# A change to a kernel

A Trainium2 kernel in Tile for eight cores. Each change is traced through the code before it is run; then its result is given, and at the end why.

## The inputs

From the reference program:

~~~python
kernel_name = 'mk_flamingo_gated_d2_seqx_r8_8b016d'
~~~

The reference program's inputs, by name, type and shape, before any split over the cores:

~~~text
x: bfloat16 [32, 128, 128]
ctx_1024: bfloat16 [32, 77, 128]
g_xattn: bfloat16 [2]
g_ffn: bfloat16 [2]
L0_xattn_Wq: bfloat16 [128, 512]
L0_xattn_Wk: bfloat16 [128, 512]
L0_xattn_Wv: bfloat16 [128, 512]
L0_xattn_Wo: bfloat16 [512, 128]
L0_xattn_bo: bfloat16 [128]
L0_ffn_Wr: bfloat16 [8, 128]
L0_ffn_br: bfloat16 [8]
L0_ffn_Wl1: bfloat16 [8, 128, 512]
L0_ffn_bl1: bfloat16 [8, 512]
L0_ffn_Wl2: bfloat16 [8, 256, 128]
L0_ffn_bl2: bfloat16 [8, 128]
L0_ffn_biases_N: bfloat16 [8]
L1_xattn_Wq: bfloat16 [128, 128]
L1_xattn_bq: bfloat16 [128]
L1_xattn_Wk: bfloat16 [128, 128]
L1_xattn_bk: bfloat16 [128]
L1_xattn_Wv: bfloat16 [128, 128]
L1_xattn_bv: bfloat16 [128]
L1_xattn_Wo: bfloat16 [128, 128]
L1_xattn_bo: bfloat16 [128]
L1_ffn_router_w: bfloat16 [8, 128]
L1_ffn_w1: bfloat16 [8, 128, 256]
L1_ffn_w2: bfloat16 [8, 256, 128]
~~~

## The kernel

This version passes the check below. Parts that the changes do not touch are left out, as marked.

~~~python
import concourse.bass as bass
import concourse.tile as tile
from concourse import mybir
from concourse.masks import make_identity
BF = mybir.dt.bfloat16
F32 = mybir.dt.float32
ALU = mybir.AluOpType
ACT = mybir.ActivationFunctionType
AX = mybir.AxisListType
ET = mybir.EngineType
CORES = ("core_a", "core_b", "hbm")
NB = 4
NK = 77
D = 128
EPS = 1e-5
SC0 = 0.125
SC1 = 1.0 / (8.0 ** 0.5)
ASIDE = (2, 5, 7)
BYPE = {(1, 0): 4, (1, 1): 0, (3, 0): 4, (3, 1): 4}
def input_shard_spec():
    return {"x": (CORES, None, None), "ctx_1024": (CORES, None, None)}
class Plan:
    HOP, SAME, BANKS, LOOK = 190, 70, 8, 150
    def __init__(self):
        self.items, self.at = [], {}
    def add(self, name, eng, cost, fn, deps=(), take=0, give=(), after=(), bonus=0):
        engs = eng if isinstance(eng, dict) else {eng: cost}
        it = dict(name=name, engs=engs, fn=fn, deps=list(deps), take=take, give=list(give), after=list(after),
                  bonus=bonus, n=len(self.items))
        assert name not in self.at, name
        self.items.append(it)
        self.at[name] = it
    def order(self):
        items, at = self.items, self.at
        users = {it["name"]: [] for it in items}
        for it in items:
            it["need"] = set(it["deps"]) | set(it["after"])
            for d in it["need"]:
                users[d].append(it)
        left = {it["name"]: len(users[it["name"]]) for it in items}
        way, stack = {}, [it for it in items if not users[it["name"]]]
        while stack:
            it = stack.pop()
            nm = it["name"]
            way[nm] = max([way[u["name"]] for u in users[nm]], default=0) + min(it["engs"].values()) + 150 + it["bonus"]
            for d in it["need"]:
                left[d] -= 1
                if left[d] == 0:
                    stack.append(at[d])
        givers = {}
        for it in items:
            for b in it["give"]:
                givers[b] = givers.get(b, 0) + 1
        free_at = [0.0] * self.BANKS
        banks_end = {}
        clock, done, todo, out = {}, {}, list(items), []
        while todo:
            cand = []
            for it in todo:
                if any(d not in done for d in it["need"]) or it["take"] > len(free_at):
                    continue
                for e, c in it["engs"].items():
                    t = clock.get(e, 0.0)
                    for d in it["deps"]:
                        f, fe = done[d]
                        t = max(t, f + (self.SAME if fe == e else self.HOP))
                    for d in it["after"]:
                        t = max(t, done[d][0])
                    if it["take"]:
                        t = max(t, sorted(free_at)[it["take"] - 1] + self.HOP)
                    cand.append((t, c - min(it["engs"].values()), -way[it["name"]], it["n"], it, e, c))
            assert cand, [it["name"] for it in todo][:10]
            first = min(cand, key=lambda k: (k[0] + k[1], k[2], k[3]))
            near = [k for k in cand if k[5] == first[5] and k[0] + k[1] <= first[0] + first[1] + self.LOOK]
            t, _, _, _, it, e, c = min(near, key=lambda k: (k[2], k[3]))
            todo.remove(it)
            clock[e] = t + c
            done[it["name"]] = (t + c, e)
            if it["take"]:
                free_at.sort()
                del free_at[: it["take"]]
            for b in it["give"]:
                givers[b] -= 1
                banks_end[b] = max(banks_end.get(b, 0.0), t + c)
                if givers[b] == 0:
                    free_at.append(banks_end[b])
            out.append((t, len(out), it, e))
        self.end = max(f for f, _ in done.values())
        self.done = done
        out.sort(key=lambda o: (o[0], o[1]))
        return [(it, e, t) for t, _, it, e in out]
def kernel(tc, ins, outs):
    nc = tc.nc
    out = outs[0][:]
    ins = {k: v[:] for k, v in ins.items()}
    from contextlib import ExitStack
    with ExitStack() as es:
        const = es.enter_context(tc.tile_pool(name="const", bufs=1))
        psum = es.enter_context(tc.tile_pool(name="psum", bufs=8, space=bass.MemoryType.PSUM))
        dram = es.enter_context(tc.tile_pool(name="dram", bufs=1, space=bass.MemoryType.DRAM))
        body(tc, nc, const, psum, dram, out, ins, es)
def body(tc, nc, const, psum, dram, out, ins, es):
    V, S, G, T = nc.vector, nc.scalar, nc.gpsimd, nc.tensor
    ENG = {"dve": V, "act": S, "pool": G}
    P = Plan()
    R = {}
    def label(name):
        return "_".join(str(n) for n in name) if isinstance(name, tuple) else name
    def sb(name, shape, dtype=BF, turn=None):
        assert name not in R, name
        kw = {} if turn is None else dict(tag=turn[0], bufs=turn[1])
        R[name] = const.tile(shape, dtype, name=label(name), **kw)
        return R[name]
    def turn(user, i, n):
        return [user] if i >= n else []
    def bank(name, dtype=F32):
        R[name] = psum.tile([128, 512 if dtype == F32 else 1024], dtype, name=label(name), tag="ps")
        return R[name]
    def mm(o, l, r, first, last=True):
        T.matmul(o, l, r, start=first, stop=last, skip_group_check=True)
    def cast(e, o, i):
        if e == "act":
            S.activation(o, i, ACT.Copy)
        else:
            ENG[e].tensor_copy(o, i)
    def evac(n, bf=False):
        return {"act": n / 1.2 + 53, "dve": n / (1.92 if bf else 0.96) + 66}
    es.enter_context(tc.manual_schedule(engines={ET.PE, ET.Activation, ET.DVE, ET.Pool}))
    dma = {"n": 0, "x": 0.0, "end": []}
    def load(name, shape, src, runs=512, part=None, q=None):
        t = R[name] if part is not None else sb(name, shape)
        dst = t[:] if part is None else part(t)
        (q or nc.sync).dma_start(out=dst, in_=src)
        size = 2
        for s in dst.shape:
            size *= s
        issue = 450 + 370 * dma["n"]
        if len(dma["end"]) >= 8:
            issue = max(issue, dma["end"][-8] + 50, dma.get("last", 0))
        dma["last"] = issue + 370
        dma["n"] += 1
        dma["x"] = max(issue + 1000, dma["x"]) + size / 340.0 * (1 if runs >= 512 else 2)
        dma["end"].append(dma["x"] + 950)
        key = ("ld", name) if ("ld", name) not in P.at else ("ld", name, dma["n"])
        P.add(key, ("q", dma["n"]), dma["end"][-1], lambda: None)
        return key
    xr = ins["x"].rearrange("b t d -> t b d")
    x_bf = sb("x", [128, NB, D])
    LX = [load("x", None, xr[:, 0:2], 256, lambda t: t[:, 0:2])]
    load("ctx", [NK, NB, D], ins["ctx_1024"].rearrange("b t d -> t b d"), 256, q=nc.scalar)
    LX.append(load("x", None, xr[:, 2:4], 256, lambda t: t[:, 2:4]))
    load("wk0", [128, 512], ins["L0_xattn_Wk"])
    load("wq0", [128, 512], ins["L0_xattn_Wq"])
    load("wv0", [128, 512], ins["L0_xattn_Wv"])
    g4 = sb("g4", [128, 4])
    LG = [
        load("g4", None, ins["g_xattn"].unsqueeze(0).broadcast_to([128, 2]), 512, lambda t: t[:, 0:2]),
        load("g4", None, ins["g_ffn"].unsqueeze(0).broadcast_to([128, 2]), 512, lambda t: t[:, 2:4]),
    ]
    load("bo0r", [128, D], ins["L0_xattn_bo"].unsqueeze(0).broadcast_to([128, D]), 256)
    load("wo0", [128, 4, D], ins["L0_xattn_Wo"].rearrange("(c p) d -> p c d", p=128), 256)
    for i in range(2):
        load(("wl1", i), [128, 4, 512], ins["L0_ffn_Wl1"][4 * i : 4 * i + 4].rearrange("n d h -> d n h"))
    load("wr0", [8, D], ins["L0_ffn_Wr"])
    load("br0", [128, 8], ins["L0_ffn_br"].unsqueeze(0).broadcast_to([128, 8]))
    load("wr1", [8, D], ins["L1_ffn_router_w"])
# ... lines 167 to 173 left out
    LBR = [
# ... lines 175 to 205 left out
    wq1 = sb("wq1", [128, 2, 8, 16])
# ... lines 207 to 211 left out
    tg = sb("tg", [128, 4], F32)
    htg = sb("htg", [128, 4], F32)
    bo0 = sb("bo0", [128, D], F32)
    bo1 = sb("bo1", [128, D], F32)
    wrT = sb("wrT", [128, 2, 8], F32)
    for g in range(2):
        for l in range(4):
            sb(("mv", l, g), [128, 2, 2], F32)
            sb(("rstd", l, g), [128, 2], F32)
            sb(("xn", l, g), [128, 2, D])
        V.memset(R["xn", 1, g][:, :, 127:128], 1.0)
        for n in ("x1", "x2", "x2b", "x3"):
            sb((n, g), [128, 256], F32)
    y = sb("y", [128, 2, 256])
    for b in range(NB):
        sb(("xb", b), [128, D], F32)
    def halves(t):
        return [t[:, 0:128], t[:, 128:256]]
    def ln(l, g, src, dep):
        wide = l % 2 == 1
        mv, rs, xn = R["mv", l, g], R["rstd", l, g], R["xn", l, g]
        w = 127 if l == 1 else 128
        for i in range(2):
            def stats(e, i=i):
                V.bn_stats(sb(("bn", l, g, i), [128, 6], F32)[:], src[i])
            P.add(("bn", l, g, i), "dve", 202, stats, [dep[i]])
            def aggr(e, i=i):
                V.bn_aggr(mv[:, i], R["bn", l, g, i][:])
            P.add(("st", l, g, i), "dve", 75, aggr, [("bn", l, g, i)])
        def rstd(e):
            ve = sb(("ve", l, g), [128, 2], F32)
            G.tensor_scalar(ve[:], mv[:, :, 1], EPS, None, ALU.add)
            G.tensor_tensor(rs[:], ve[:], mhalf[:, 0:2], ALU.pow)
        P.add(("rstd", l, g), "pool", 950, rstd, [("st", l, g, 0), ("st", l, g, 1)])
        for i in range(2):
            def app(e, i=i):
                ENG[e].tensor_scalar(
                    xn[:, i, 0:w], src[i][:, 0:w], mv[:, i, 0:1], rs[:, i : i + 1], ALU.subtract, ALU.mult
                )
            P.add(("app", l, g, i), {"dve": 256 if l else 223, "pool": 750}, 0, app, [("rstd", l, g)])
        def tr(e):
            ps = bank(("xnT_ps", l, g), BF)
            for i in range(2):
                T.transpose(ps[:, i * 128 : (i + 1) * 128], xn[:, i], ident[:])
        P.add(("tr", l, g), "pe", 130, tr, [("app", l, g, 0), ("app", l, g, 1)], take=1)
        def cp(e):
            t = sb(("xnT", l, g), [128, 256])
            cast(e, t[:], R["xnT_ps", l, g][:, 0:256])
        P.add(("xnT", l, g), evac(256, True), 0, cp, [("tr", l, g)], give=[("xnT_ps", l, g)])
        if wide:
            def trf(e):
                ps = bank(("xT_ps", l, g))
                for i in range(2):
                    T.transpose(ps[:, i * 128 : (i + 1) * 128], src[i], ident_f[:])
            P.add(("trf", l, g), "pe", 440, trf, dep, take=1)
            def cpf(e):
                t = sb(("xT", l, g), [128, 256], F32)
                cast(e, t[:], R["xT_ps", l, g][:, 0:256])
            P.add(("xT", l, g), evac(256), 0, cpf, [("trf", l, g)], give=[("xT_ps", l, g)])
            router(l, g)
    def router(l, g):
# ... lines 273 to 275 left out
        def t(s, w=8):
            return sb(k("_" + s), [128, 2, w], F32)
        def wide8(ap):
            return ap.unsqueeze(1).broadcast_to([128, 2, 8])
        def r_mm(e):
            ps = bank(k("ps"))
            for i in range(2):
                mm(ps[:, i * 8 : i * 8 + 8], R["xT", l, g][:, i * 128 : (i + 1) * 128], wrT[:, lw], i == 0)
        P.add(k("mm"), "pe", 60, r_mm, [("xT", l, g), "wrT"], take=1)
        def pv():
            return R[k("ps")][:, 0:16].rearrange("p (i n) -> p i n", i=2)
        if lw == 0:
            def r_r(e):
                V.tensor_tensor(t("r")[:], pv(), rs[:].unsqueeze(2).broadcast_to([128, 2, 8]), ALU.mult)
            P.add(k("r"), "dve", 85, r_r, [k("mm"), ("rstd", l, g)], give=[k("ps")])
            def r_z(e):
                V.tensor_tensor(t("z")[:], R[k("_r")][:], wide8(R["bz"][:]), ALU.add)
            P.add(k("z"), "dve", 85, r_z, [k("r"), "bz"])
            def r_s(e):
                V.tensor_tensor(t("s")[:], R[k("_r")][:], wide8(R["br0"][:]), ALU.add)
            P.add(k("s"), "dve", 85, r_s, [k("r"), ("ld", "br0")])
        else:
            def r_z(e):
                V.tensor_copy(t("z")[:], pv())
            P.add(k("z"), "dve", 85, r_z, [k("mm")], give=[k("ps")])
        def r_m8(e):
            m8 = t("m8")
            for i in range(2):
                V.max(m8[:, i], R[k("_z")][:, i])
        P.add(k("m8"), "dve", 160, r_m8, [k("z")])
        def r_mk(e):
            V.tensor_tensor(t("mk")[:], R[k("_z")][:], R[k("_m8")][:, :, 1:2].broadcast_to([128, 2, 8]), ALU.is_ge)
        P.add(k("mk"), "dve", 85, r_mk, [k("m8")])
        if lw == 0:
            def r_ms(e):
                V.tensor_tensor(t("ms")[:], R[k("_mk")][:], R[k("_s")][:], ALU.mult)
            P.add(k("ms"), "dve", 85, r_ms, [k("mk"), k("s")])
            def r_sum(e):
                V.tensor_reduce(t("sum", 1)[:], R[k("_ms")][:], AX.X, ALU.add)
            P.add(k("sum"), "dve", 85, r_sum, [k("ms")])
        else:
            def r_sum(e):
                V.tensor_tensor(t("sum", 1)[:], R[k("_m8")][:, :, 0:1], R[k("_m8")][:, :, 1:2], ALU.add)
            P.add(k("sum"), "dve", 75, r_sum, [k("m8")])
        sk = "_s" if lw == 0 else "_z"
        def r_d(e):
            V.scalar_tensor_tensor(
                t("d")[:], R[k("_sum")][:].broadcast_to([128, 2, 8]), -0.5, R[k(sk)][:], ALU.mult, ALU.add
            )
        P.add(k("d"), "dve", 85, r_d, [k("sum")])
        def r_th(e):
            th = t("th")
            if lw == 0:
                S.activation(th[:], R[k("_d")][:], ACT.Tanh)
            else:
                for i in range(2):
                    S.activation(th[:, i], R[k("_d")][:, i], ACT.Tanh, scale=rs[:, i : i + 1])
        P.add(k("th"), "act", 320 if lw else 107, r_th, [k("d"), ("rstd", l, g)])
        def r_ew(e):
            V.scalar_tensor_tensor(t("ew")[:], R[k("_th")][:], 1.0, R[k("_mk")][:], ALU.add, ALU.mult)
        P.add(k("ew"), "dve", 85, r_ew, [k("th"), k("mk")])
        def r_tr(e):
            ps = bank(k("ewps"))
            for i in range(2):
                T.transpose(ps[:8, i * 128 : (i + 1) * 128], R[k("_ew")][:, i], ident_f[:])
        P.add(k("tr"), "pe", 430, r_tr, [k("ew")], take=1)
        def r_ewT(e):
            ewT = sb(("ewT", l, g), [8, 256])
            cast(e, ewT[:], R[k("ewps")][:8, 0:256])
        P.add(("ewT", l, g), evac(256), 0, r_ewT, [k("tr")], give=[k("ewps")])
        def r_out(e):
            scratch = dram.tile([8, 256], BF, name=f"ew_hbm{l}{g}")
            R["hbm", l, g] = scratch
            nc.sync.dma_start(out=scratch[:], in_=R["ewT", l, g][:])
            n0 = BYPE[l, g]
            ewB = sb(("ewB", l, g), [128, 8, 256], turn=("ewB", 3))
            nc.sync.dma_start(
                out=ewB[:, n0:8].rearrange("p n t -> p (n t)"),
                in_=scratch[n0:8].rearrange("n t -> (n t)").unsqueeze(0).broadcast_to([128, (8 - n0) * 256]),
            )
        P.add(("ewB", l, g), ("ewq", l, g), 5500, r_out, [("ewT", l, g)])
        for n in range(0, BYPE[l, g], 2):
            def bcast(e, n=n):
                ps = bank(("ewps", l, g, n))
                for i in range(2):
                    mm(ps[:, i * 256 : (i + 1) * 256], sel[:, n + i], R["ewT", l, g][:], i == 0)
            P.add(("ewb", l, g, n), "pe", 230, bcast, [("ewT", l, g)], take=1)
    def c_tr(e):
        ps = bank("ctxT_ps", BF)
        for b in range(NB):
            T.transpose(ps[:, b * 78 : b * 78 + NK], R["ctx"][:, b, :], ident[:NK, :NK])
    P.add("c_tr", "pe", 250, c_tr, [("ld", "ctx")], take=1)
    def c_T(e):
        ctxT = sb("ctxT", [128, NB * NK])
        cast(
            e, ctxT[:].rearrange("p (b k) -> p b k", b=NB),
            R["ctxT_ps"][:, : NB * 78].rearrange("p (b k) -> p b k", b=NB)[:, :, :NK],
        )
    P.add("ctxT", evac(308, True), 0, c_T, ["c_tr"], give=["ctxT_ps"])
    for c in range(4):
        def k0(e, c=c):
            mm(bank(("k0ps", c))[:, : NB * NK], R["wk0"][:, c * 128 : (c + 1) * 128], R["ctxT"][:], True)
        P.add(("k0", c), "pe", 150, k0, ["ctxT", ("ld", "wk0")], take=1)
        def k0e(e, c=c):
            cast(e, sb(("kT0", c), [128, NB * NK])[:], R["k0ps", c][:, : NB * NK])
        P.add(("kT0", c), evac(308), 0, k0e, [("k0", c)], give=[("k0ps", c)])
    for g in range(2):
        ln(0, g, [x_bf[:, 2 * g], x_bf[:, 2 * g + 1]], [LX[g], LX[g]])
        for h in range(2):
            def q0(e, g=g, h=h):
                ps = bank(("q0ps", g, h))
                for i in range(2):
                    c = 2 * h + i
                    mm(ps[:, i * 256 : (i + 1) * 256], R["wq0"][:, c * 128 : (c + 1) * 128], R["xnT", 0, g][:], i == 0)
            P.add(("q0", g, h), "pe", 230, q0, [("xnT", 0, g), ("ld", "wq0")], take=1)
            def q0e(e, g=g, h=h):
                cast(e, sb(("qT0", g, h), [128, 512])[:], R["q0ps", g, h][:])
            P.add(("qT0", g, h), evac(512), 0, q0e, [("q0", g, h)], give=[("q0ps", g, h)])
    for b in range(NB):
        def mv0(e, b=b):
            mm(bank(("v0ps", b))[:NK, :], R["ctxT"][:, b * NK : (b + 1) * NK], R["wv0"][:], True)
        P.add(("v0m", b), "pe", 230, mv0, ["ctxT", ("ld", "wv0")], take=1)
        def mv0e(e, b=b):
            cast(e, v0[b][:, :, 0:64], R["v0ps", b][:NK].rearrange("p (h d) -> p h d", h=8))
        P.add(("v0", b), evac(512), 0, mv0e, [("v0m", b)], give=[("v0ps", b)])
    def gates(e):
        S.activation(tg[:], g4[:], ACT.Tanh)
    P.add("tg", "act", 100, gates, LG)
    def gates2(e):
        V.tensor_scalar(htg[:], tg[:], 0.5, None, ALU.mult)
        V.tensor_scalar(bo0[:], R["bo0r"][:], tg[:, 0:1], None, ALU.mult)
    P.add("bo0", "dve", 270, gates2, ["tg", ("ld", "bo0r")])
    def gates3(e):
        V.tensor_scalar(bo1[:], R["bo1r"][:], tg[:, 1:2], None, ALU.mult)
    P.add("bo1", "dve", 200, gates3, ["tg", ("ld", "bo1r")])
    for b in range(NB):
        def xb(e, b=b):
            G.tensor_tensor(R["xb", b][:], x_bf[:, b], bo0[:], ALU.add)
        P.add(("xb", b), "pool", 381, xb, ["bo0", LX[b // 2]])
    for n in range(8):
        def wl(e, n=n):
            mm(bank(("wlps", n))[:], cm[:], R["wl1", n // 4][:, n % 4], True)
        P.add(("wl", n), "pe", 230, wl, [("ld", ("wl1", n // 4))], take=1)
        def wle(e, n=n):
            cast(e, wl1t[0:127, n, :], R["wlps", n][0:127, :])
        P.add(("wl1t", n), evac(512), 0, wle, [("wl", n)], give=[("wlps", n)])
    def wr(e):
        for n in ("wr0", "wr1"):
            m = sb(n + "m", [8, 1], F32)
            c = sb(n + "c", [8, D], F32)
            V.tensor_reduce(m[:], R[n][:], AX.X, ALU.add)
            V.tensor_scalar(m[:], m[:], 1.0 / D, None, ALU.mult)
            V.tensor_scalar(c[:], R[n][:], m[:], None, ALU.subtract)
        V.tensor_tensor(sb("bz", [128, 8], F32)[:], R["br0"][:], R["bN0"][:], ALU.add)
    P.add("wrc", "dve", 1200, wr, [("ld", "wr0"), ("ld", "br0"), ("ld", "wr1"), ("ld", "bN0")])
    P.add("bz", "dve", 0, lambda e: None, ["wrc"])
    def wrt(e):
        ps = bank("wr_ps")
        T.transpose(ps[:, 0:8], R["wr0c"][:], ident_f[:8, :8])
        T.transpose(ps[:, 8:16], R["wr1c"][:], ident_f[:8, :8])
    P.add("wrtr", "pe", 120, wrt, ["wrc"], take=1)
    def wre(e):
        V.tensor_copy(wrT[:], R["wr_ps"][:, 0:16].rearrange("p (t n) -> p t n", t=2))
    P.add("wrT", "dve", 81, wre, ["wrtr"], give=["wr_ps"])
    def z1(e):
        V.tensor_reduce(msk[:], ident[:].rearrange("p (t s r) -> p s t r", t=2, s=4), AX.XY, ALU.add)
    P.add("msk", "dve", 202, z1, [])
    def z1b(e):
        for t in (wq1, wk1, bra):
            G.memset(t[:], 0.0)
        G.memset(bra[:, 1, :, :, 8:9], 1.0)
    P.add("z1", "pool", 1000, z1b, [])
    def z2(e):
        for t in mE:
            G.memset(t[:], 0.0)
    P.add("z2", "pool", 1080, z2, ["z1"])
    def z3(e):
        G.tensor_copy(wq1[:, :, :, 0:8], R["wq1r"][:].rearrange("p (B h d) -> p B h d", B=2, h=8))
    P.add("z3", "pool", 230, z3, ["z1", ("ld", "wq1r")])
    def z4(e):
        G.tensor_copy(wk1[:, :, :, 0:8], R["wk1r"][:].rearrange("p (B h d) -> p B h d", B=2, h=8))
    P.add("z4", "pool", 230, z4, ["z1", ("ld", "wk1r")])
    def z5(e):
        G.tensor_copy(
            bra[:, :, :, :, 0:8].rearrange("p t B h d -> p (t B) h d"),
            R["brow"][:].rearrange("p t (B h d) -> p (t B) h d", B=2, h=8),
        )
    P.add("z5", "pool", 340, z5, ["z1"] + LBR)
    def bc(e):
        ps = bank("bcps")
        for t in range(2):
            for B in range(2):
                mm(ps[:, 2 * t + B : 2 * t + B + 1], bra[:, t, B].rearrange("p h d -> p (h d)"), one1[:], t + B == 0)
    P.add("bc", "pe", 150, bc, ["z5"], take=1)
    def bce(e):
        V.tensor_copy(sb("bcol", [128, 4], F32)[:], R["bcps"][:, 0:4])
    P.add("bcol", "dve", 80, bce, ["bc"], give=["bcps"])
    k1 = sb("k1", [128, 2, NB * NK])
    for B in range(2):
        def k1m(e, B=B):
            mm(bank(("k1ps", B))[:, : NB * NK], wk1[:, B].rearrange("p h d -> p (h d)"), R["ctxT"][:], True)
        P.add(("k1m", B), "pe", 150, k1m, ["z4", "ctxT"], take=1)
        def k1e(e, B=B):
            bias = R["bcol"][:, 2 + B : 3 + B]
            if e == "act":
                S.activation(k1[:, B], R["k1ps", B][:, : NB * NK], ACT.Identity, bias=bias)
            else:
                V.tensor_scalar(k1[:, B], R["k1ps", B][:, : NB * NK], bias, None, ALU.add)
        P.add(("k1", B), {"act": 400, "dve": 400}, 0, k1e, [("k1m", B), "bcol"], give=[("k1ps", B)])
    for p in range(4):
        def kqf(e, p=p):
            t = sb(("kq", p), [128, 2, NB * NK])
            if e == "act":
                S.activation(t[:], k1[:], ACT.Copy, scale=msk[:, p : p + 1])
            else:
                V.tensor_scalar(t[:], k1[:], msk[:, p : p + 1], None, ALU.mult)
        P.add(("kq", p), {"dve": 300, "act": 690}, 0, kqf, [("k1", 0), ("k1", 1), "msk"])
    KQ = [("kq", p) for p in range(4)]
    def v1m(e):
        ps = bank("v1ps")
        for b in range(NB):
            mm(ps[:NK, b * 128 : (b + 1) * 128], R["ctxT"][:, b * NK : (b + 1) * NK], R["wv1"][:], b == 0)
    P.add("v1m", "pe", 230, v1m, ["ctxT", ("ld", "wv1")], take=1)
    def v1e(e):
        V.tensor_tensor(
            v1[:, :, :, 0:8], R["v1ps"][:NK, :].rearrange("p (b h d) -> p b h d", b=4, h=16),
            R["bv1"][:].rearrange("p (h d) -> p h d", h=16).unsqueeze(1).broadcast_to([NK, NB, 16, 8]), ALU.add,
        )
    P.add("v1", "dve", 600, v1e, ["v1m", ("ld", "bv1")], give=["v1ps"])
    EXP0 = [("exp0", b, t) for b in range(NB) for t in range(2)]
    for b in range(NB):
        g = b // 2
        def q0_(c, b=b, g=g):
            return R["qT0", g, c // 2][:, (c % 2) * 256 + (b % 2) * 128 : (c % 2) * 256 + (b % 2 + 1) * 128]
        ks = slice(b * NK, (b + 1) * NK)
        def s0(e, b=b, ks=ks, q0_=q0_):
            sp = [bank(("s0ps", b, t)) for t in range(2)]
            for c in range(4):
                for t in range(2):
                    r = slice(64 * t, 64 * t + 64)
                    mm(sp[t][:, c * NK : (c + 1) * NK], q0_(c)[r], R["kT0", c][r, ks], c == 0)
        P.add(("s0", b), "pe", 350, s0, [("qT0", g, 0), ("qT0", g, 1)] + [("kT0", c) for c in range(4)], take=2)
        for t in range(2):
            def mx(e, b=b, t=t):
                V.tensor_reduce(
                    sb(("m0", b, t), [128, 4])[:], R["s0ps", b, t][:, : 4 * NK].rearrange("p (c k) -> p c k", c=4),
                    AX.X, ALU.max, negate=True,
                )
            P.add(("m0", b, t), "dve", 385, mx, [("s0", b)], give=[("s0ps", b, t)])
        def qk(e, b=b, ks=ks, q0_=q0_):
            st = [bank(("st0ps", b, t)) for t in range(2)]
            for c in range(4):
                for t in range(2):
                    r = slice(64 * t, 64 * t + 64)
                    mm(st[t][:NK, c * 128 : (c + 1) * 128], R["kT0", c][r, ks], q0_(c)[r], c == 0, False)
        P.add(("qk0", b), "pe", 430, qk, [("m0", b, 0)], take=2)
        for t in range(2):
            def m0m(e, b=b, t=t):
                for c in range(4):
                    mm(
                        R["st0ps", b, t][:NK, c * 128 : (c + 1) * 128],
                        R["m0", b, t][:, c : c + 1].broadcast_to([128, NK]), ident[:], False,
                    )
            P.add(("m0m", b, t), "pe", 240, m0m, [("qk0", b), ("m0", b, t)])
            def ex(e, b=b, t=t):
                pT = sb(("pT0", b, t), [NK, 4, 128], turn=("pT0", 7))
                S.activation(pT[:].rearrange("p c q -> p (c q)"), R["st0ps", b, t][:NK], ACT.Exp, scale=SC0)
            P.add(("exp0", b, t), "act", 478, ex, [("m0m", b, t)], give=[("st0ps", b, t)], after=turn(("pv0", b - 3, t), b, 3))
            def pv(e, b=b, t=t):
                op = bank(("o0ps", b, t))
                for c in range(4):
                    mm(op[:, c * 65 : (c + 1) * 65], R["pT0", b, t][:, c], v0[b][:, 2 * c + t], c == 0)
            P.add(("pv0", b, t), "pe", 130, pv, [("exp0", b, t), ("v0", b)], take=1)
            def rcp(e, b=b, t=t):
                ov = R["o0ps", b, t][:, :260].rearrange("p (c e) -> p c e", c=4)
                V.reciprocal(sb(("rc0", b, t), [128, 4, 1], F32)[:], ov[:, :, 64:65])
            P.add(("rc0", b, t), "dve", 95, rcp, [("pv0", b, t)])
            def on(e, b=b, t=t):
                if ("o0", b) not in R:
                    sb(("o0", b), [128, 4, 2, 64])
                ov = R["o0ps", b, t][:, :260].rearrange("p (c e) -> p c e", c=4)
                rc = R["rc0", b, t]
                V.tensor_tensor(R["o0", b][:, :, t], ov[:, :, 0:64], rc[:].broadcast_to([128, 4, 64]), ALU.mult)
            P.add(("o0", b, t), "dve", 340, on, [("rc0", b, t)], give=[("o0ps", b, t)])
        def ot(e, b=b):
            tp = bank(("oT0ps", b), BF)
            for c in range(4):
                T.transpose(
                    tp[:, c * 128 : (c + 1) * 128], R["o0", b][:, c].rearrange("p t d -> p (t d)"), ident[:]
                )
        P.add(("ot0", b), "pe", 230, ot, [("o0", b, 0), ("o0", b, 1)], take=1)
        def ote(e, b=b):
            cast(e, sb(("oT0", b), [128, 512])[:], R["oT0ps", b][:, :512])
        P.add(("oT0", b), evac(512, True), 0, ote, [("ot0", b)], give=[("oT0ps", b)])
        def y0(e, b=b):
            yp = bank(("y0ps", b))
            for c in range(4):
                mm(yp[:, 0:128], R["oT0", b][:, c * 128 : (c + 1) * 128], R["wo0"][:, c], c == 0, c == 3)
        P.add(("y0", b), "pe", 230, y0, [("oT0", b), ("ld", "wo0")], take=1)
        def x1f(e, b=b, g=g):
            V.scalar_tensor_tensor(
                halves(R["x1", g])[b % 2], R["y0ps", b][:, 0:128], tg[:, 0:1], R["xb", b][:], ALU.mult, ALU.add
            )
        P.add(("x1", b), "dve", 263, x1f, [("y0", b), ("xb", b)], give=[("y0ps", b)])
    for g in range(2):
        ln(1, g, halves(R["x1", g]), [("x1", 2 * g), ("x1", 2 * g + 1)])
    def experts_y(l, j, w, wname, bias, hdep):
        g, n = j // 8, j % 8
        def ym(e):
            if n == 0:
                yp = bank(("yps", l, g))
                if bias:
                    for i in range(2):
                        mm(
                            yp[:, i * 128 : (i + 1) * 128], R["ewT", l, g][:, i * 128 : (i + 1) * 128], R["bl2"][:],
                            i == 0, False,
                        )
            yp = R["yps", l, g]
            h = R["h", l, j]
            for i in range(2):
                for c in range(2):
                    mm(
                        yp[:, i * 128 : (i + 1) * 128], h[:, c * 256 + i * 128 : c * 256 + (i + 1) * 128], R[w][:, n, c],
                        not bias and n == 0 and c == 0 and i == 0, n == 7 and c == 1,
                    )
        deps = [hdep, ("ld", w)]
        if bias:
            deps += [("ewT", l, g), ("ld", "bl2")]
        P.add(
            ("y", l, j), "pe", 230, ym, deps, take=1 if n == 0 else 0,
            after=[("y", l, j - 1)] if n else [],
        )
    SILU = [("silu", j) for j in range(16)]
    def table(name, func, after):
        def f(e):
            S.activation(sb(("table", name), [1, 1], F32)[:], warm[:], func)
        P.add(("table", name), "act", 1380, f, [], after=after)
        return [("table", name)]
    SILU_ON = table("silu", ACT.Silu, EXP0)
    for j in range(16):
# ... lines 616 to 618 left out
            def xs(e, j=j, g=g, n=n, pe=pe):
                t = sb(("xs", j), [128, 2, 256])
                w = R["ewps", 1, g, n][:].rearrange("p (n t) -> p n t", n=2) if pe else R["ewB", 1, g][:, n : n + 2]
                ENG[e].tensor_tensor(
                    t[:], w, R["xnT", 1, g][:].unsqueeze(1).broadcast_to([128, 2, 256]), ALU.mult
                )
# ... lines 625 to 628 left out
        def am(e, j=j, g=g, n=n):
            ap_ = bank(("aps", j))
            for c in range(2):
                mm(ap_[:, c * 256 : (c + 1) * 256], wl1t[:, n, c * 128 : (c + 1) * 128], R["xnT", 1, g][:], c == 0)
        P.add(("a", j), "pe", 230, am, [("xnT", 1, g), ("wl1t", n), LB1], take=1, after=EXP0[-1:] + turn(("silu", j - 3), j, 3))
        def si(e, j=j):
            S.activation(sb(("silu", j), [128, 512], turn=("silu", 9))[:], R["aps", j][:], ACT.Silu)
        P.add(("silu", j), "act", 478, si, [("a", j)], give=[("aps", j)], after=SILU_ON + turn(("h", 1, j - 8), j, 8))
        def bm(e, j=j, n=n):
            bp = bank(("bps", j))
            xs_ = R["xs", j // 2 * 2][:, j % 2]
            for c in range(2):
                mm(bp[:, c * 256 : (c + 1) * 256], wl1t[:, n, 256 + c * 128 : 256 + (c + 1) * 128], xs_, c == 0)
# ... lines 642 to 644 left out
            def be(e, j=j):
                cast(e, sb(("bsb", j), [128, 512], turn=("bsb", 4))[:], R["bps", j][:])
            P.add(("bsb", j), "act", 478, be, [("b", j)], give=[("bps", j)])
        def hf(e, j=j, aside=aside):
            ENG[e].tensor_tensor(
                sb(("h", 1, j), [128, 512], turn=("h1", 7))[:], R["bsb" if aside else "bps", j][:], R["silu", j][:],
                ALU.mult,
            )
        if aside:
            P.add(("h", 1, j), {"dve": 335, "pool": 1107}, 0, hf, [("bsb", j), ("silu", j)], after=turn(("y", 1, j - 6), j, 6))
        else:
            P.add(
                ("h", 1, j), "dve", 598, hf, [("b", j), ("silu", j)], give=[("bps", j)],
                after=turn(("y", 1, j - 6), j, 6),
            )
        experts_y(1, j, "wl2", "wl2", True, ("h", 1, j))
    for g in range(2):
        def x2f(e, g=g):
            V.scalar_tensor_tensor(
                R["x2", g][:], R["yps", 1, g][:, 0:256], htg[:, 2:3], R["x1", g][:], ALU.mult, ALU.add
            )
        P.add(("x2", g), "dve", 396, x2f, [("y", 1, 8 * g + 7)], give=[("yps", 1, g)])
        ln(2, g, halves(R["x2", g]), [("x2", g)] * 2)
        for i in range(2):
            def x2bf(e, g=g, i=i):
                G.tensor_tensor(halves(R["x2b", g])[i], halves(R["x2", g])[i], bo1[:], ALU.add)
            P.add(("x2b", g, i), "pool", 381, x2bf, [("x2", g), "bo1"], after=[("rstd", 2, g)])
    EXP1 = [("exp1", u, t) for u in range(8) for t in range(2)]
    EXP1_ON = table("exp", ACT.Exp, SILU)
    for g in range(2):
        def q1m(e, g=g):
            ps = bank(("q1ps", g))
            for B in range(2):
                mm(ps[:, B * 256 : (B + 1) * 256], wq1[:, B].rearrange("p h d -> p (h d)"), R["xnT", 2, g][:], B == 0)
        P.add(("q1m", g), "pe", 230, q1m, [("xnT", 2, g), "z3"], take=1)
        for B in range(2):
            def q1e(e, g=g, B=B):
                q = sb(("q1", g, B), [128, 256])
                src, bias = R["q1ps", g][:, B * 256 : (B + 1) * 256], R["bcol"][:, B : B + 1]
                if e == "act":
                    S.activation(q[:], src, ACT.Identity, bias=bias)
                else:
                    V.tensor_scalar(q[:], src, bias, None, ALU.add)
            P.add(("q1", g, B), {"act": 360, "dve": 350}, 0, q1e, [("q1m", g), "bcol"], give=[("q1ps", g)])
    for u in range(8):
        b, B = u // 2, u % 2
        g = b // 2
        qs = slice((b % 2) * 128, (b % 2 + 1) * 128)
        ks = slice(b * NK, (b + 1) * NK)
        def s1(e, u=u, g=g, B=B, qs=qs, ks=ks):
            sp = [bank(("s1ps", u, t)) for t in range(2)]
            for p in range(4):
                for t in range(2):
                    r = slice(64 * t, 64 * t + 64)
                    mm(sp[t][:, p * NK : (p + 1) * NK], R["q1", g, B][r, qs], R["kq", p][r, B, ks], p == 0)
        P.add(("s1", u), "pe", 350, s1, [("q1", g, B)] + KQ, take=2)
        for t in range(2):
            def mx1(e, u=u, t=t):
                V.tensor_reduce(
                    mE[u][:, 4 * t : 4 * t + 4, 8], R["s1ps", u, t][:, : 4 * NK].rearrange("p (s k) -> p s k", s=4),
                    AX.X, ALU.max, negate=True,
                )
            P.add(("m1", u, t), "dve", 385, mx1, [("s1", u), "z2"], give=[("s1ps", u, t)])
        def mt(e, u=u, g=g, B=B, qs=qs):
            mp = bank(("mTps", u))[:, 0:128]
            mm(mp, wq1[:, B].rearrange("p h d -> p (h d)"), R["xnT", 2, g][:, qs], True, False)
            mm(mp, mE[u][:].rearrange("p h d -> p (h d)"), ident[:], False)
        P.add(("mT", u), "pe", 130, mt, [("m1", u, 0), ("m1", u, 1)], take=1)
        def q2f(e, u=u, g=g, B=B, qs=qs):
            t, src, bias = sb(("q2", u), [128, 128]), R["mTps", u][:, 0:128], R["bcol"][:, B : B + 1]
            if e == "act":
                S.activation(t[:], src, ACT.Identity, bias=bias)
            else:
                V.tensor_scalar(t[:], src, bias, None, ALU.add)
        P.add(("q2", u), {"dve": 215, "act": 255}, 0, q2f, [("mT", u)], give=[("mTps", u)])
        def st1(e, u=u, B=B, ks=ks):
            st = [bank(("st1ps", u, t)) for t in range(2)]
            for p in range(4):
                for t in range(2):
                    r = slice(64 * t, 64 * t + 64)
                    mm(st[t][:NK, p * 128 : (p + 1) * 128], R["kq", p][r, B, ks], R["q2", u][r, :], p == 0)
        P.add(("st1", u), "pe", 430, st1, [("q2", u)], take=2, after=turn(("exp1", u - 2, 1), u, 2))
        for t in range(2):
            def ex1(e, u=u, t=t):
                pT = sb(("pT1", u, t), [NK, 4, 128], turn=("pT1", 9))
                S.activation(pT[:].rearrange("p c q -> p (c q)"), R["st1ps", u, t][:NK], ACT.Exp, scale=SC1)
            P.add(("exp1", u, t), "act", 478, ex1, [("st1", u)], give=[("st1ps", u, t)], after=EXP1_ON + turn(("pv1", u - 4), u, 4))
        def pv1(e, u=u, b=b, B=B):
            if B == 0:
                bank(("o1ps", b))
            for h in range(8):
                hh = 8 * B + h
                mm(R["o1ps", b][:, hh * 9 : hh * 9 + 9], R["pT1", u, h // 4][:, h % 4], v1[:, b, hh], hh == 0)
# ... lines 738 to 741 left out
    for b in range(NB):
        g, i = b // 2, b % 2
        def rcp1(e, b=b):
            ov = R["o1ps", b][:, :144].rearrange("p (h e) -> p h e", h=16)
            V.reciprocal(sb(("rc1", b), [128, 16, 1], F32)[:], ov[:, :, 8:9])
        P.add(("rc1", b), "dve", 200, rcp1, [("pv1", 2 * b), ("pv1", 2 * b + 1)])
        def on1(e, b=b):
            ov = R["o1ps", b][:, :144].rearrange("p (h e) -> p h e", h=16)
            rc = R["rc1", b]
            o = sb(("o1", b), [128, 128])
            V.tensor_tensor(
                o[:].rearrange("p (h e) -> p h e", h=16), ov[:, :, 0:8], rc[:].broadcast_to([128, 16, 8]), ALU.mult
            )
        P.add(("o1", b), "dve", 210, on1, [("rc1", b)], give=[("o1ps", b)])
        def ot1(e, b=b):
            T.transpose(bank(("oT1ps", b), BF)[:, 0:128], R["o1", b][:], ident[:])
        P.add(("ot1", b), "pe", 70, ot1, [("o1", b)], take=1)
        def ote1(e, b=b):
            cast(e, sb(("oT1", b), [128, 128])[:], R["oT1ps", b][:, 0:128])
        P.add(("oT1", b), evac(128, True), 0, ote1, [("ot1", b)], give=[("oT1ps", b)])
        def y1(e, b=b):
            mm(bank(("y1ps", b))[:, 0:128], R["oT1", b][:], R["wo1"][:], True)
        P.add(("y1", b), "pe", 70, y1, [("oT1", b), ("ld", "wo1")], take=1)
        def x3f(e, b=b, g=g, i=i):
            V.scalar_tensor_tensor(
                halves(R["x3", g])[i], R["y1ps", b][:, 0:128], tg[:, 1:2], halves(R["x2b", g])[i], ALU.mult, ALU.add
            )
        P.add(("x3", b), "dve", 263, x3f, [("y1", b), ("x2b", g, i)], give=[("y1ps", b)])
    for g in range(2):
        ln(3, g, halves(R["x3", g]), [("x3", 2 * g), ("x3", 2 * g + 1)])
    GELU_ON = table("gelu", ACT.Gelu, EXP1)
    for j in range(16):
        g, n = j // 8, j % 8
        def gm(e, j=j, g=g, n=n):
            gp = bank(("gps", j))
            for c in range(2):
                mm(gp[:, c * 256 : (c + 1) * 256], R["w1"][:, n, c * 128 : (c + 1) * 128], R["xnT", 3, g][:], c == 0)
        P.add(("g", j), "pe", 230, gm, [("xnT", 3, g), ("ld", "w1")], take=1, after=EXP1[-2:] + turn(("gelu", j - 3), j, 3))
        def ge(e, j=j):
            S.activation(sb(("gelu", j), [128, 512], turn=("gelu", 11))[:], R["gps", j][:], ACT.Gelu)
        P.add(("gelu", j), "act", 478, ge, [("g", j)], give=[("gps", j)], after=GELU_ON + turn(("h", 3, j - 10), j, 10))
        pe = n < BYPE[3, g]
        def hs(e, j=j, g=g, n=n, pe=pe):
            h = sb(("h", 3, j), [128, 512], turn=("h3", 9))
            if pe:
                w = R["ewps", 3, g, n // 2 * 2][:, n % 2 * 256 : (n % 2 + 1) * 256].unsqueeze(1)
            else:
                w = R["ewB", 3, g][:, n : n + 1]
            ENG[e].tensor_tensor(
                h[:].rearrange("p (c t) -> p c t", c=2), R["gelu", j][:].rearrange("p (c t) -> p c t", c=2),
                w.broadcast_to([128, 2, 256]), ALU.mult,
            )
        P.add(
            ("h", 3, j), {"dve": 600} if pe else {"dve": 335, "pool": 1107}, 0, hs,
            [("gelu", j), ("ewb", 3, g, n // 2 * 2) if pe else ("ewB", 3, g)],
            give=[("ewps", 3, g, n // 2 * 2)] if pe else [], after=turn(("y", 3, j - 8), j, 8),
        )
        experts_y(3, j, "w2", "w2", False, ("h", 3, j))
    for g in range(2):
        def yf(e, g=g):
            V.scalar_tensor_tensor(y[:, g], R["yps", 3, g][:, 0:256], htg[:, 3:4], R["x3", g][:], ALU.mult, ALU.add)
        P.add(("yout", g), "dve", 396, yf, [("y", 3, 8 * g + 7)], give=[("yps", 3, g)], bonus=0 if g else 3000)
    every = [sb(("every", g), [128, 8, 256]) for g in range(2)]
    outv = out.rearrange("(r g b) t d -> g b t r d", r=8, g=2)
    cc = es.enter_context(
        tc.collective(replica_groups=[list(range(8))], shared_outs=[every[0][:], every[1][:]], sems=2)
    )
    for g in range(2):
        def send(e, g=g):
            cc.remote_dma_broadcast_einops(every[g][:], y[:, g], remote_sem=cc.sems[g], repeat="R p f -> S p R f")
            cc.wait_inc(cc.sems[g], 16, acquire=[every[g][:]])
            for b, q in enumerate((nc.sync, nc.scalar if g else nc.sync)):
                q.dma_start(out=outv[g][b], in_=every[g][:, :, b * 128 : (b + 1) * 128])
        P.add(("send", g), "pool", 100, send, [("yout", g)], after=[("send", 0), ("yout", 1)] if g else [("ewB", 3, 1)])
    for it, e, t in P.order():
        it["fn"](e) if not isinstance(e, tuple) or e[0] == "ewq" else None
~~~

## The check

Each version is built for the chip and then run in the instruction-level simulator with its race detector on. The run must end, and the outputs must be finite and agree with the reference within bounds. A version can fail by a data race, a semaphore race, a deadlock, NaN or inf, wrong values, a read of memory that it has not written, or a refusal by the build. The simulator fills memory that was never written with NaN and refuses most reads of bytes that still belong to an earlier tile. Tile gives a tile its slot at its first write; tiles of one tag take their slots in the order in which the code first writes them, while other ready work may be reordered; a deadlock over slots is found when the kernel is built.

## Change 1, to the kernel above

~~~diff
--- before.py
+++ after.py
@@ -144,11 +144,11 @@
         key = ("ld", name) if ("ld", name) not in P.at else ("ld", name, dma["n"])
         P.add(key, ("q", dma["n"]), dma["end"][-1], lambda: None)
         return key
-    xr = ins["x"].rearrange("b t d -> t b d")
-    x_bf = sb("x", [128, NB, D])
-    LX = [load("x", None, xr[:, 0:2], 256, lambda t: t[:, 0:2])]
+    xr = ins["x"].rearrange("(g b) (r i) d -> g (b r) (i d)", g=2, i=2)
+    x_bf = sb("x", [128, 2, 256])
+    LX = [load("x", None, xr[0], 512, lambda t: t[:, 0])]
     load("ctx", [NK, NB, D], ins["ctx_1024"].rearrange("b t d -> t b d"), 256, q=nc.scalar)
-    LX.append(load("x", None, xr[:, 2:4], 256, lambda t: t[:, 2:4]))
+    LX.append(load("x", None, xr[1], 512, lambda t: t[:, 1]))
     load("wk0", [128, 512], ins["L0_xattn_Wk"])
     load("wq0", [128, 512], ins["L0_xattn_Wq"])
     load("wv0", [128, 512], ins["L0_xattn_Wv"])
@@ -223,10 +223,16 @@
         for n in ("x1", "x2", "x2b", "x3"):
             sb((n, g), [128, 256], F32)
     y = sb("y", [128, 2, 256])
-    for b in range(NB):
-        sb(("xb", b), [128, D], F32)
+    for g in range(2):
+        sb(("xb", g), [128, 2, D], F32)
+        sb(("oT0", g), [128, 4, 2, 2, 64])
+        sb(("oT1", g), [128, 2, 2, 64])
     def halves(t):
         return [t[:, 0:128], t[:, 128:256]]
+    def of_batch(t, b):
+        return t.rearrange("p (i b r) -> p i b r", i=2, b=2)[:, :, b % 2]
+    def two(t):
+        return t.rearrange("p (i r) -> p i r", i=2)
     def ln(l, g, src, dep):
         wide = l % 2 == 1
         mv, rs, xn = R["mv", l, g], R["rstd", l, g], R["xn", l, g]
@@ -380,7 +386,7 @@
             cast(e, sb(("kT0", c), [128, NB * NK])[:], R["k0ps", c][:, : NB * NK])
         P.add(("kT0", c), evac(308), 0, k0e, [("k0", c)], give=[("k0ps", c)])
     for g in range(2):
-        ln(0, g, [x_bf[:, 2 * g], x_bf[:, 2 * g + 1]], [LX[g], LX[g]])
+        ln(0, g, halves(x_bf[:, g]), [LX[g], LX[g]])
         for h in range(2):
             def q0(e, g=g, h=h):
                 ps = bank(("q0ps", g, h))
@@ -408,10 +414,13 @@
     def gates3(e):
         V.tensor_scalar(bo1[:], R["bo1r"][:], tg[:, 1:2], None, ALU.mult)
     P.add("bo1", "dve", 200, gates3, ["tg", ("ld", "bo1r")])
-    for b in range(NB):
-        def xb(e, b=b):
-            G.tensor_tensor(R["xb", b][:], x_bf[:, b], bo0[:], ALU.add)
-        P.add(("xb", b), "pool", 381, xb, ["bo0", LX[b // 2]])
+    for g in range(2):
+        def xb(e, g=g):
+            G.tensor_tensor(
+                R["xb", g][:], x_bf[:, g].rearrange("p (i d) -> p i d", i=2),
+                bo0[:].unsqueeze(1).broadcast_to([128, 2, D]), ALU.add,
+            )
+        P.add(("xb", g), "pool", 640, xb, ["bo0", LX[g]])
     for n in range(8):
         def wl(e, n=n):
             mm(bank(("wlps", n))[:], cm[:], R["wl1", n // 4][:, n % 4], True)
@@ -506,7 +515,7 @@
     for b in range(NB):
         g = b // 2
         def q0_(c, b=b, g=g):
-            return R["qT0", g, c // 2][:, (c % 2) * 256 + (b % 2) * 128 : (c % 2) * 256 + (b % 2 + 1) * 128]
+            return of_batch(R["qT0", g, c // 2][:, (c % 2) * 256 : (c % 2 + 1) * 256], b)
         ks = slice(b * NK, (b + 1) * NK)
         def s0(e, b=b, ks=ks, q0_=q0_):
             sp = [bank(("s0ps", b, t)) for t in range(2)]
@@ -527,7 +536,7 @@
             for c in range(4):
                 for t in range(2):
                     r = slice(64 * t, 64 * t + 64)
-                    mm(st[t][:NK, c * 128 : (c + 1) * 128], R["kT0", c][r, ks], q0_(c)[r], c == 0, False)
+                    mm(two(st[t][:NK, c * 128 : (c + 1) * 128]), R["kT0", c][r, ks], q0_(c)[r], c == 0, False)
         P.add(("qk0", b), "pe", 430, qk, [("m0", b, 0)], take=2)
         for t in range(2):
             def m0m(e, b=b, t=t):
@@ -564,21 +573,29 @@
                     tp[:, c * 128 : (c + 1) * 128], R["o0", b][:, c].rearrange("p t d -> p (t d)"), ident[:]
                 )
         P.add(("ot0", b), "pe", 230, ot, [("o0", b, 0), ("o0", b, 1)], take=1)
-        def ote(e, b=b):
-            cast(e, sb(("oT0", b), [128, 512])[:], R["oT0ps", b][:, :512])
+        def ote(e, b=b, g=g):
+            cast(
+                e, R["oT0", g][:, :, :, b % 2], R["oT0ps", b][:, :512].rearrange("p (c i r) -> p c i r", c=4, i=2)
+            )
         P.add(("oT0", b), evac(512, True), 0, ote, [("ot0", b)], give=[("oT0ps", b)])
-        def y0(e, b=b):
-            yp = bank(("y0ps", b))
-            for c in range(4):
-                mm(yp[:, 0:128], R["oT0", b][:, c * 128 : (c + 1) * 128], R["wo0"][:, c], c == 0, c == 3)
-        P.add(("y0", b), "pe", 230, y0, [("oT0", b), ("ld", "wo0")], take=1)
-        def x1f(e, b=b, g=g):
+    for g in range(2):
+        def y0(e, g=g):
+            yp = bank(("y0ps", g))
+            for i in range(2):
+                for c in range(4):
+                    mm(
+                        yp[:, i * 128 : (i + 1) * 128], R["oT0", g][:, c, i].rearrange("p b r -> p (b r)"),
+                        R["wo0"][:, c], c + i == 0, c == 3,
+                    )
+        P.add(("y0", g), "pe", 440, y0, [("oT0", 2 * g), ("oT0", 2 * g + 1), ("ld", "wo0")], take=1)
+        def x1f(e, g=g):
             V.scalar_tensor_tensor(
-                halves(R["x1", g])[b % 2], R["y0ps", b][:, 0:128], tg[:, 0:1], R["xb", b][:], ALU.mult, ALU.add
-            )
-        P.add(("x1", b), "dve", 263, x1f, [("y0", b), ("xb", b)], give=[("y0ps", b)])
-    for g in range(2):
-        ln(1, g, halves(R["x1", g]), [("x1", 2 * g), ("x1", 2 * g + 1)])
+                R["x1", g][:], R["y0ps", g][:, 0:256], tg[:, 0:1], R["xb", g][:].rearrange("p i d -> p (i d)"),
+                ALU.mult, ALU.add,
+            )
+        P.add(("x1", g), "dve", 396, x1f, [("y0", g), ("xb", g)], give=[("y0ps", g)])
+    for g in range(2):
+        ln(1, g, halves(R["x1", g]), [("x1", g)] * 2)
     def experts_y(l, j, w, wname, bias, hdep):
         g, n = j // 8, j % 8
         def ym(e):
@@ -665,10 +682,12 @@
             )
         P.add(("x2", g), "dve", 396, x2f, [("y", 1, 8 * g + 7)], give=[("yps", 1, g)])
         ln(2, g, halves(R["x2", g]), [("x2", g)] * 2)
-        for i in range(2):
-            def x2bf(e, g=g, i=i):
-                G.tensor_tensor(halves(R["x2b", g])[i], halves(R["x2", g])[i], bo1[:], ALU.add)
-            P.add(("x2b", g, i), "pool", 381, x2bf, [("x2", g), "bo1"], after=[("rstd", 2, g)])
+        def x2bf(e, g=g):
+            G.tensor_tensor(
+                R["x2b", g][:].rearrange("p (i d) -> p i d", i=2), R["x2", g][:].rearrange("p (i d) -> p i d", i=2),
+                bo1[:].unsqueeze(1).broadcast_to([128, 2, D]), ALU.add,
+            )
+        P.add(("x2b", g), "pool", 640, x2bf, [("x2", g), "bo1"], after=[("rstd", 2, g)])
     EXP1 = [("exp1", u, t) for u in range(8) for t in range(2)]
     EXP1_ON = table("exp", ACT.Exp, SILU)
     for g in range(2):
@@ -689,14 +708,13 @@
     for u in range(8):
         b, B = u // 2, u % 2
         g = b // 2
-        qs = slice((b % 2) * 128, (b % 2 + 1) * 128)
         ks = slice(b * NK, (b + 1) * NK)
-        def s1(e, u=u, g=g, B=B, qs=qs, ks=ks):
+        def s1(e, u=u, g=g, b=b, B=B, ks=ks):
             sp = [bank(("s1ps", u, t)) for t in range(2)]
             for p in range(4):
                 for t in range(2):
                     r = slice(64 * t, 64 * t + 64)
-                    mm(sp[t][:, p * NK : (p + 1) * NK], R["q1", g, B][r, qs], R["kq", p][r, B, ks], p == 0)
+                    mm(sp[t][:, p * NK : (p + 1) * NK], of_batch(R["q1", g, B][r], b), R["kq", p][r, B, ks], p == 0)
         P.add(("s1", u), "pe", 350, s1, [("q1", g, B)] + KQ, take=2)
         for t in range(2):
             def mx1(e, u=u, t=t):
@@ -705,12 +723,12 @@
                     AX.X, ALU.max, negate=True,
                 )
             P.add(("m1", u, t), "dve", 385, mx1, [("s1", u), "z2"], give=[("s1ps", u, t)])
-        def mt(e, u=u, g=g, B=B, qs=qs):
+        def mt(e, u=u, g=g, b=b, B=B):
             mp = bank(("mTps", u))[:, 0:128]
-            mm(mp, wq1[:, B].rearrange("p h d -> p (h d)"), R["xnT", 2, g][:, qs], True, False)
+            mm(two(mp), wq1[:, B].rearrange("p h d -> p (h d)"), of_batch(R["xnT", 2, g][:], b), True, False)
             mm(mp, mE[u][:].rearrange("p h d -> p (h d)"), ident[:], False)
         P.add(("mT", u), "pe", 130, mt, [("m1", u, 0), ("m1", u, 1)], take=1)
-        def q2f(e, u=u, g=g, B=B, qs=qs):
+        def q2f(e, u=u, B=B):
             t, src, bias = sb(("q2", u), [128, 128]), R["mTps", u][:, 0:128], R["bcol"][:, B : B + 1]
             if e == "act":
                 S.activation(t[:], src, ACT.Identity, bias=bias)
@@ -756,19 +774,24 @@
         def ot1(e, b=b):
             T.transpose(bank(("oT1ps", b), BF)[:, 0:128], R["o1", b][:], ident[:])
         P.add(("ot1", b), "pe", 70, ot1, [("o1", b)], take=1)
-        def ote1(e, b=b):
-            cast(e, sb(("oT1", b), [128, 128])[:], R["oT1ps", b][:, 0:128])
+        def ote1(e, b=b, g=g):
+            cast(e, R["oT1", g][:, :, b % 2], two(R["oT1ps", b][:, 0:128]))
         P.add(("oT1", b), evac(128, True), 0, ote1, [("ot1", b)], give=[("oT1ps", b)])
-        def y1(e, b=b):
-            mm(bank(("y1ps", b))[:, 0:128], R["oT1", b][:], R["wo1"][:], True)
-        P.add(("y1", b), "pe", 70, y1, [("oT1", b), ("ld", "wo1")], take=1)
-        def x3f(e, b=b, g=g, i=i):
+    for g in range(2):
+        def y1(e, g=g):
+            yp = bank(("y1ps", g))
+            for i in range(2):
+                mm(
+                    yp[:, i * 128 : (i + 1) * 128], R["oT1", g][:, i].rearrange("p b r -> p (b r)"), R["wo1"][:], i == 0
+                )
+        P.add(("y1", g), "pe", 120, y1, [("oT1", 2 * g), ("oT1", 2 * g + 1), ("ld", "wo1")], take=1)
+        def x3f(e, g=g):
             V.scalar_tensor_tensor(
-                halves(R["x3", g])[i], R["y1ps", b][:, 0:128], tg[:, 1:2], halves(R["x2b", g])[i], ALU.mult, ALU.add
-            )
-        P.add(("x3", b), "dve", 263, x3f, [("y1", b), ("x2b", g, i)], give=[("y1ps", b)])
-    for g in range(2):
-        ln(3, g, halves(R["x3", g]), [("x3", 2 * g), ("x3", 2 * g + 1)])
+                R["x3", g][:], R["y1ps", g][:, 0:256], tg[:, 1:2], R["x2b", g][:], ALU.mult, ALU.add
+            )
+        P.add(("x3", g), "dve", 396, x3f, [("y1", g), ("x2b", g)], give=[("y1ps", g)])
+    for g in range(2):
+        ln(3, g, halves(R["x3", g]), [("x3", g)] * 2)
     GELU_ON = table("gelu", ACT.Gelu, EXP1)
     for j in range(16):
         g, n = j // 8, j % 8
@@ -802,7 +825,7 @@
             V.scalar_tensor_tensor(y[:, g], R["yps", 3, g][:, 0:256], htg[:, 3:4], R["x3", g][:], ALU.mult, ALU.add)
         P.add(("yout", g), "dve", 396, yf, [("y", 3, 8 * g + 7)], give=[("yps", 3, g)], bonus=0 if g else 3000)
     every = [sb(("every", g), [128, 8, 256]) for g in range(2)]
-    outv = out.rearrange("(r g b) t d -> g b t r d", r=8, g=2)
+    outv = out.rearrange("(k g b) (r i) d -> g (b r) k (i d)", k=8, g=2, i=2)
     cc = es.enter_context(
         tc.collective(replica_groups=[list(range(8))], shared_outs=[every[0][:], every[1][:]], sems=2)
     )
@@ -810,8 +833,7 @@
         def send(e, g=g):
             cc.remote_dma_broadcast_einops(every[g][:], y[:, g], remote_sem=cc.sems[g], repeat="R p f -> S p R f")
             cc.wait_inc(cc.sems[g], 16, acquire=[every[g][:]])
-            for b, q in enumerate((nc.sync, nc.scalar if g else nc.sync)):
-                q.dma_start(out=outv[g][b], in_=every[g][:, :, b * 128 : (b + 1) * 128])
+            nc.sync.dma_start(out=outv[g], in_=every[g][:])
         P.add(("send", g), "pool", 100, send, [("yout", g)], after=[("send", 0), ("yout", 1)] if g else [("ewB", 3, 1)])
     for it, e, t in P.order():
         it["fn"](e) if not isinstance(e, tuple) or e[0] == "ewq" else None
~~~

### Trace

1. Hunks in order.
   - `xr`, `x_bf` and the `LX` loads: x becomes [128, 2, 256], with partition (b r), free (i d) and token t = 2r + i.
   - Tile declarations: `xb`, `oT0` and `oT1` are now per g; helpers `of_batch` and `two` appear.
   - `ln(0)` takes `halves(x_bf[:, g])`.
   - `xb`: one Pool add per g.
   - `q0_`, and with it `s0` and `qk`: the batch slice is strided.
   - `ote`, `y0`, `x1f`, `ln(1)`: `y0ps` is per g.
   - `x2bf`: one Pool add per g.
   - `s1`, `mt`, `q2f`: `qs` is removed.
   - `ote1`, `y1`, `x3f`, `ln(3)`: `y1ps` is per g.
   - `outv` and `send`: one output DMA per g instead of two.

2. Load. `xr = ins["x"].rearrange("(g b) (r i) d -> g (b r) (i d)", g=2, i=2)` acts on a core's [4, 128, 128] share. The stride of r is 256 elements with count 64, so 64·256 = 16384, exactly the stride of b. Thus (b r) is one step of 256 with count 128, and (i d) is 256 contiguous elements. `xr[0]` is [128, 256] and `t[:, 0]` is [128, 256], so the shapes agree. g=0 writes x_bf[:, 0] and g=1 writes x_bf[:, 1]. Together they cover the tile before `ln(0, g)` reads its half, under `LX[g]`. Each row is 512 bytes.

3. Does the token order survive the layernorm? `halves(x_bf[:, g])[i]` holds batches 2g and 2g+1 at tokens 2r+i, with partition 64·(b%2)+r. Statistics are per partition over 128 d values, one token each, which is right. `tr` writes column i·128 + partition, so xnT columns run (i b r). The split `"p (i b r) -> p i b r", i=2, b=2` gives r=64, and `[:, :, b % 2]` picks [p, 2, 64] at offset 64·(b%2), step 128. For b=0 the columns are 0..63 and 128..191; for b=3 (g=1) they are 64..127 and 192..255. That is exactly one batch, in order (i r).

4. `q0_(c)`: for c=0 it takes columns 0:256 of `qT0[g, 0]`, for c=3 columns 256:512 of `qT0[g, 1]`. Each is [128, 256] before the split, matching `q0`, which writes chunk c=2h+i at i·256. `[r]` then slices 64 partitions from 0 or 64.
   As stationary operand in `s0` this is [64, 2, 64], 128 columns, output 128 partitions by 77. Is a two-level free pattern legal? The Trainium skill's SBUF page says an operand is a start address with step/count pairs in a 4-D layout, partitions coming from dim 0 alone. Here dim 0 steps one row and the later dims step 128 and 1 within the 512-element row. Legal for the hardware; any further builder check on stationary shape is not visible.

5. `qk`: output `two(st[t][:NK, c*128:(c+1)*128])` is [77, 2, 64] and the moving operand [64, 2, 64], so the shapes agree. Output (i r) is contiguous, 128 fp32. `m0` carries partition q in order (i r), since it reduces `s0ps`, whose rows are the stationary columns in that order. `m0m` against `ident` puts m0[q] in column q of the same bank, so maxima and scores meet on the same token. c=0 starts the bank; c=1..3 find clear bits and overwrite; `m0m` then adds on set bits. The split output covers the same 128 columns, so the bits are the ones `m0m` needs.

6. `pv` and `on` keep rows (i r); `ot` gives oT0ps column c·128 + i·64 + r. `ote` reads `"p (c i r) -> p c i r", c=4, i=2` → [128, 4, 2, 64]. It writes `R["oT0", g][:, :, :, b % 2]`, from [128, 4, 2, 2, 64] with axes c, i, b, r: also [128, 4, 2, 64]. Three free dims fit.
   Who writes all the bytes before `y0`? b=2g writes slot 0 and b=2g+1 slot 1, and `y0` needs `("oT0", 2 * g), ("oT0", 2 * g + 1)`. The two casts may sit on ACT and DVE, but their bytes are disjoint and Tile tracks the tile. The tile is now declared once, up front.

7. `y0` accumulation. Stationary `R["oT0", g][:, c, i]` is [128, 2, 64], contiguous, merged to 128 columns (b r). Order: i=0, c=0 starts; c=1..3 add in columns 0:128. Then i=1, c=0 has `c + i == 0` false. Does it add onto stale data? The PSUM page says `first_mm` clears the bits of the whole 2 KiB bank on the written quadrants, here all four, and the earlier matmuls set only columns 0:128. Columns 128:256 are clear, so the first write overwrites and c=1..3 add. The stop at i=0, c=3 changes nothing.

8. `x1f`: `y0ps[:, 0:256]`, `xb[g]` flattened to 256 and `x1[g]` all run (i d) on partition (b r). Only one tensor input is in PSUM. `xb` adds `bo0` broadcast to [128, 2, D] on Pool, all SBUF. `ln(1)` receives `[("x1", g)] * 2`; `need` is a set, so `left` counts correctly.

9. The router and expert layers index only by i·128 + partition, with `ewT`, `xnT` and `h` sharing that order; they need no batch split. Part of `router` is left out, but the printed lines never use b. `x2bf` gives x2b the same (i d) shape, and `x3f` waits on `("x2b", g)`.

10. Layer 2. `s1` uses `of_batch(R["q1", g, B][r], b)`, [64, 2, 64] from a [128, 256] tile, as in step 4. `mt` writes `two(mp)` from [128, 2, 64], then `mE` with `ident` adds on the same 128 columns; rows of `mE` come from `s1ps` in order (i r). `q2` is therefore (i r), then `st1`, `pT1`, `o1`, `oT1ps`. For u=7, b=3, g=1 the slice starts at 64. No printed line still uses `qs`; the four lines after the `pv1` body are left out.

11. `ote1` writes `[:, :, b % 2]` of [128, 2, 2, 64] from `two(...)`: [128, 2, 64] both sides. `y1` starts on i=0 and i=1 overwrites clear columns, closed as in step 7. `x3f` matches.

12. Could banks run out? `y0` and `y1` take one bank per g where the removed items took one per batch, and hold none while waiting for the second batch. The dropped names `("x1", b)`, `("x3", b)`, `("xb", b)` have their users replaced in the same diff. SBUF bytes are level: oT0 4×1 KiB against 2×2 KiB, xb 4×512 against 2×1024.

13. Output. `"(k g b) (r i) d -> g (b r) k (i d)"` gives [128, 8, 256] for `outv[g]`, the shape of `every[g]`. Rank k, row 64b+r, element (i d) lands at batch 4k+2g+b, token 2r+i, inverse to step 2. The DMA follows `wait_inc(... acquire=[every[g][:]])` on the same tile, so moving g=1's second half from scalar to sync loses no order.

14. Weighing: no printed line breaks. The riskiest access is the strided stationary operand of `s0` and `s1`; `[:, :, b % 2]` keeps it inside its row with 128 columns, and `two(...)` matches the shapes where it is the moving operand. The remaining doubt is a builder check on such an operand. The forecast is that the version passes.

Verdict before the run: it passes the check (chance of passing: 88 in 100).

### Result

The version was refused by the build.

~~~text
AssertionError: matmul: the stationary operand (lhsT) lowers to [[512, 64], [128, 2], [1, 64]], which must be a [K, M] pattern with exactly one free dimension (got 3 dims including the partition dim); slice or rearrange lhsT so its free dims merge (the compiler back end: "RHS AP can only have one free dimension")
~~~

## Trying a fix

The build wants one free dimension in lhsT. In [[512, 64], [128, 2], [1, 64]], 512 is the row of `qT0`, 64 the partitions of `r`, and [128, 2], [1, 64] the split that `of_batch` makes in `q0_`. Step 128 is not 64, so the two do not merge. `s0` passes that slice as stationary operand; `s1` repeats the slip with `q1`. The change caused it by making `q0_` strided over columns (i b r). A repair can give each batch 128 adjacent columns, still in order (i r). Reordering in `cp` for layers 0 and 2 serves both: only `q0`, `q1m` and `mt` are printed users of those `xnT` tiles, and layers 1 and 3 keep (i b r). `of_batch` becomes a plain slice, and the outputs in `qk` and `mt` lose `two`.

~~~diff
--- before.py
+++ after.py
@@ -231,5 +231,5 @@
         return [t[:, 0:128], t[:, 128:256]]
     def of_batch(t, b):
-        return t.rearrange("p (i b r) -> p i b r", i=2, b=2)[:, :, b % 2]
+        return t[:, (b % 2) * 128 : (b % 2 + 1) * 128]
     def two(t):
         return t.rearrange("p (i r) -> p i r", i=2)
@@ -263,5 +263,11 @@
         def cp(e):
             t = sb(("xnT", l, g), [128, 256])
-            cast(e, t[:], R["xnT_ps", l, g][:, 0:256])
+            if wide:
+                cast(e, t[:], R["xnT_ps", l, g][:, 0:256])
+            else:
+                cast(
+                    e, t[:].rearrange("p (b i r) -> p b i r", b=2, i=2),
+                    R["xnT_ps", l, g][:, 0:256].rearrange("p (i b r) -> p b i r", i=2, b=2),
+                )
         P.add(("xnT", l, g), evac(256, True), 0, cp, [("tr", l, g)], give=[("xnT_ps", l, g)])
         if wide:
@@ -537,5 +543,5 @@
                 for t in range(2):
                     r = slice(64 * t, 64 * t + 64)
-                    mm(two(st[t][:NK, c * 128 : (c + 1) * 128]), R["kT0", c][r, ks], q0_(c)[r], c == 0, False)
+                    mm(st[t][:NK, c * 128 : (c + 1) * 128], R["kT0", c][r, ks], q0_(c)[r], c == 0, False)
         P.add(("qk0", b), "pe", 430, qk, [("m0", b, 0)], take=2)
         for t in range(2):
@@ -726,5 +732,5 @@
         def mt(e, u=u, g=g, b=b, B=B):
             mp = bank(("mTps", u))[:, 0:128]
-            mm(two(mp), wq1[:, B].rearrange("p h d -> p (h d)"), of_batch(R["xnT", 2, g][:], b), True, False)
+            mm(mp, wq1[:, B].rearrange("p h d -> p (h d)"), of_batch(R["xnT", 2, g][:], b), True, False)
             mm(mp, mE[u][:].rearrange("p h d -> p (h d)"), ident[:], False)
         P.add(("mT", u), "pe", 130, mt, [("m1", u, 0), ("m1", u, 1)], take=1)
~~~

Both stationary slices are now [64, 128] with one free step of 1. Columns of each batch stay (i r), so `m0`, `mE`, `ote` and `ote1` keep their meaning; `y0` and `y1` merge (b r) from contiguous bytes. No tile or bank is added. The new cast reads PSUM with three free dims, as `ote` already writes. A second fault hidden behind the first, in the output DMA or the merged groups, is the main risk, and a modest one. Chance of passing: 87 in 100.

The patched version passed the check.

The run confirms that the build takes the patched operands and that the values agree; the patched version was not run on a chip. It does not test the `s1` side or the `mt` hunk alone. The patch cures the fault for the check: `cp` really reorders the tokens, and no wait is added. It gives up the single column order for `xnT`, since layers 0 and 2 now differ from 1 and 3. The printed code shows no other place to mend.

## Why change 1 failed

The rule comes from the message: a matmul's stationary operand must have exactly one free dimension after its dims are merged. Before the change each batch was one run of 128 adjacent columns of `qT0` and of `q1`, so `s0` and `s1` met the rule without any flattening. The refusal printed is that of `s0`, by the row of 512 elements; the build stopped there, so no message shows `s1`.

On a chip. The build refuses this version, so no program exists and nothing reaches a chip.

The trace in hindsight. Step 4 went wrong. It found the pattern, "[64, 2, 64], 128 columns", then called it "Legal for the hardware" from the SBUF page's general 4-D operand layout. That is a general layout for operands, and the build's limit on a stationary one is narrower. The step left "any further builder check" open, and step 14 still forecast a pass on the ground that the slice stays "inside its row with 128 columns". Step 10 repeated the error with "as in step 4" for `s1`.

The printed code pointed the other way. Stationary operands with two free axes are flattened before `mm`: `wq1[:, B].rearrange("p h d -> p (h d)")`, `mE[u][:].rearrange("p h d -> p (h d)")`, and in this very diff `R["oT0", g][:, c, i].rearrange("p b r -> p (b r)")`. Only `of_batch` could not be flattened. Steps 7 and 13, on accumulation and the output inverse, hold, and the patched version keeps both as they were.

To carry over. When a slice given to a matmul becomes strided, check which role it plays: as the stationary operand its free dimensions must merge into one, so where gaps separate the runs, reorder them in an earlier copy, as the repair does.
